# A change to a kernel

A Trainium2 kernel in raw Bass. Each change is traced through the code before it is run; then its result is given, and at the end why.

## The inputs

From the reference program:

~~~python
kernel_name = 'mk_flamingo_gated_d1_seqx_r8_3b58e6'
~~~

The reference program's inputs, by name, type and shape:

~~~text
x: float32 [8, 128, 512]
ctx_4096: float32 [8, 128, 512]
mask_BxSxS2_bk0: bool [8, 128, 128]
g_xattn: float32 [1]
g_ffn: float32 [1]
L0_xattn_position_bias: float32 [32, 128, 128]
L0_xattn_ln_weight: float32 [512]
L0_xattn_w_q: float32 [4096, 512]
L0_xattn_w_k: float32 [4096, 512]
L0_xattn_w_v: float32 [4096, 512]
L0_xattn_w_out: float32 [512, 4096]
L0_ffn_base_W: float32 [512, 512]
L0_ffn_gate_W: float32 [28, 512]
L0_ffn_lora_A: float32 [28, 8, 512]
L0_ffn_lora_B: float32 [28, 512, 8]
~~~

## The kernel

This version passes the check below.

~~~python
from contextlib import ExitStack
import concourse.bass as bass
from concourse import mybir
F32 = mybir.dt.float32
F32R = mybir.dt.float32r
U8 = mybir.dt.uint8
U32 = mybir.dt.uint32
ALU = mybir.AluOpType
ACT = mybir.ActivationFunctionType
AX = mybir.AxisListType
P = 128
B, S, D = 8, 128, 512
H, DH = 32, 128
E, R, TOP = 28, 8, 2
SCALING = 16 / R
EPS = 1e-5
NEG = -1e30
T = B * S
C = D // P
HP = 2
NPH = H // HP
HALF = T // 2
UNITS = HP * 2
BU = B // 2
QK = 2 * UNITS
VC = B // 2
PROJ = QK + VC
BANKS = 4
WQ, WK, WV, WO = range(4)
WN = C * HP * DH
ER = E * R
Q32 = 32
ERH = ER // 2
G = B // 2
LG = 256
def build(nc, x, ctx_t, weights, bias, mask, g_x, g_f, ln_w, out):
    ctx = ExitStack()
    with ctx:
        def sb(name, shape, dt=F32):
            return ctx.enter_context(nc.sbuf_tensor(name, shape, dt))
        def sem(name):
            return ctx.enter_context(nc.semaphore(name))
        def bank(name):
            return ctx.enter_context(nc.psum_tensor(name, [P, 512], F32))
        xt_hi, xt_lo = sb("xt_hi", [P, C, T], F32R), sb("xt_lo", [P, C, T], F32R)
        ct_hi, ct_lo = sb("ct_hi", [P, C, T], F32R), sb("ct_lo", [P, C, T], F32R)
        w_hi, w_lo = sb("w_hi", [P, 4, WN], F32R), sb("w_lo", [P, 4, WN], F32R)
        w_raw = sb("w_raw", [P, 4, WN])
        qt, kt = sb("qt", [P, HP, T]), sb("kt", [P, HP, T])
        v_sb = sb("v_sb", [P, B, HP * DH])
        at_hi, at_lo = sb("at_hi", [P, HP, T], F32R), sb("at_lo", [P, HP, T], F32R)
        acc = sb("acc", [P, B, D])
        bias_sb = sb("bias_sb", [P, HP, S])
        comb = sb("comb", [P, HP, B, S])
        mask_u8 = sb("mask_u8", [P, B, S], U8)
        mask_add = sb("mask_add", [P, B, S])
        row_any = sb("row_any", [P, B])
        probs = sb("probs", [P, UNITS, BU, S])
        probs_t = sb("probs_t", [P, 2, BU, S])
        neg_max, row_sum, row_scale = (sb(n, [P, UNITS, BU]) for n in ("neg_max", "row_sum", "row_scale"))
        ident = sb("ident", [P, P])
        lnw = sb("lnw", [P, D])
        gates = sb("gates", [P, 2])
        tanh_g = sb("tanh_g", [P, 2])
        stats = sb("stats", [P, B, 6])
        mean_var = sb("mean_var", [P, B, 2])
        pow_half = sb("pow_half", [P, B])
        var_e, rstd, newton = sb("var_e", [P, B]), sb("rstd", [P, B]), sb("newton", [P, B])
        rms = sb("rms", [P, B])
        shift = sb("shift", [P, B])
        warm = sb("warm", [P, 1])
        expert_id = sb("expert_id", [P, E])
        top_v, top_i, top_f = sb("top_v", [P, B, 8]), sb("top_i", [P, B, 8], U32), sb("top_f", [P, B, 8])
        gap, e_gap, gate1, gate2 = (sb(n, [P, B]) for n in ("gap", "e_gap", "gate1", "gate2"))
        pick1, pick2 = sb("pick1", [P, G, E]), sb("pick2", [P, G, E])
        hg = sb("hg", [P, G, ER])
        hgt_hi, hgt_lo = sb("hgt_hi", [ERH, 2, 2, P], F32R), sb("hgt_lo", [ERH, 2, 2, P], F32R)
        score_ps = [bank(f"score_ps{i}") for i in range(2)]
        turn_ps, pv_ps = bank("turn_ps"), bank("pv_ps")
        proj_ps = [bank(f"proj_ps{i}") for i in range(BANKS)]
        ctx_raw = [t[:, i, :] for t in (qt, kt) for i in range(HP)]
        xn = comb[:, :, :, :].rearrange("p h (a b) s -> p (h a) (b s)", b=D // S)
        xf = v_sb[:, :, :].rearrange("p (i n) d -> p i (n d)", n=2)
        result = probs[:, :, :, :].rearrange("p n b s -> p n (b s)")
        x_again = [w_raw[:, i // 2, (i % 2) * D:(i % 2 + 1) * D] for i in range(6)] + [qt[:, 0, i * D:(i + 1) * D] for i in range(2)]
        base_w = [w[:, 0:2, :].rearrange("p a (c n) -> p (a c) n", n=D) for w in (w_hi, w_lo)]
        lg_w = [w[:, 2, :].rearrange("p (c n) -> p c n", n=LG) for w in (w_hi, w_lo)]
        lb_w = [w[0:ERH, 3, :].rearrange("p (e n) -> p e n", n=D) for w in (w_hi, w_lo)]
        xn_ps = [score_ps[0], score_ps[1], turn_ps, pv_ps]
        at_last = (ct_hi, ct_lo)
        wo_last = (ct_hi[:, HP, :], ct_lo[:, HP, :])
        LAST = NPH - 1
        def half(t):
            return slice(t * HALF, (t + 1) * HALF)
        def lg_ps(i):
            return (turn_ps, pv_ps)[i % G // 2][:, (i % 2) * LG:(i % 2 + 1) * LG]
        hgt_ps = proj_ps[3][0:ERH, :].rearrange("p (i e s) -> p i e s", i=2, e=2)
        x_in = [sem(f"x_in{i}") for i in range(4)]
        ctx_in = [[sem(f"ctx_in{c}_{t}") for c in range(C)] for t in range(2)]
        w_in = [sem(f"w_in{k}") for k in range(4)]
        wk_half_in, wk_half_hi, wk_half_lo = sem("wk_half_in"), sem("wk_half_hi"), sem("wk_half_lo")
        bias_in, mask_in, small_in = sem("bias_in"), sem("mask_in"), sem("small_in")
        x2_in = [sem(f"x2_in{i}") for i in range(B)]
        stored = [sem(f"stored{i}") for i in range(UNITS)]
        w_hi_done = [sem(f"w_hi_done{k}") for k in range(4)]
        w_lo_done = [sem(f"w_lo_done{k}") for k in range(4)]
        ctx_hi_done, ctx_lo_done = sem("ctx_hi_done"), sem("ctx_lo_done")
        ident_zero, ident_done, pow_const, ids_done = sem("ident_zero"), sem("ident_done"), sem("pow_const"), sem("ids_done")
        dve_step = sem("dve_step")
        var_done, rstd0_done = sem("var_done"), sem("rstd0_done")
        xn_done, xt_turned = sem("xn_done"), sem("xt_turned")
        xt_hi_done, xt_lo_done = sem("xt_hi_done"), sem("xt_lo_done")
        acc_done = sem("acc_done")
        mask_done, comb_done, tanh_done = sem("mask_done"), sem("comb_done"), sem("tanh_done")
        proj_done, proj_copied = sem("proj_done"), sem("proj_copied")
        scores_done, biased, max_done = sem("scores_done"), sem("biased"), sem("max_done")
        exp_done, scaled, probs_done = sem("exp_done"), sem("scaled"), sem("probs_done")
        turned, turn_copied = sem("turned"), sem("turn_copied")
        pv_done, at_hi_done, at_split = sem("pv_done"), sem("at_hi_done"), sem("at_split")
        out_done, first_share = sem("out_done"), sem("first_share")
        resid_done, shift_done = sem("resid_done"), sem("shift_done")
        xf_done, xf_turned, xf_hi_done, xf_lo_done = sem("xf_done"), sem("xf_turned"), sem("xf_hi_done"), sem("xf_lo_done")
        logits_done, gap_done, e_gap_done = sem("logits_done"), sem("gap_done"), sem("e_gap_done")
        hg_done, hg_turned, hg_hi_done, hg_lo_done = sem("hg_done"), sem("hg_turned"), sem("hg_hi_done"), sem("hg_lo_done")
        ffn_done, final_done = sem("ffn_done"), sem("final_done")
        block = ctx.enter_context(nc.Block())
        @block.sync
        def _(sp):
            def load_w(k, p):
                sp.dma_start(w_raw[:, k, :], weights[p, k] if isinstance(p, int)
                             else weights[bass.ds(p, 1), k].rearrange("a p n -> p (a n)")).then_inc(w_in[k], 16)
            def load_x(i):
                sp.dma_start(acc[:, 2 * i:2 * i + 2, :], x[2 * i:2 * i + 2].rearrange("b s d -> s b d")).then_inc(x_in[i], 16)
            def load_ctx(c, t):
                sp.dma_start(ctx_raw[c][:, half(t)], ctx_t[c][:, half(t)]).then_inc(ctx_in[t][c], 16)
            sp.dma_start(w_raw[:, WK, 0:WN // 2], weights[0, WK][:, 0:WN // 2]).then_inc(wk_half_in, 16)
            load_ctx(0, 0)
            load_ctx(1, 0)
            sp.dma_start(w_raw[:, WK, WN // 2:WN], weights[0, WK][:, WN // 2:WN]).then_inc(w_in[WK], 16)
            load_ctx(2, 0)
            load_ctx(3, 0)
            for c in range(C):
                load_ctx(c, 1)
            load_x(0)
            load_x(1)
            load_w(WV, 0)
            load_x(2)
            load_x(3)
            sp.dma_start(lnw[:, :], ln_w.rearrange("(a n) -> a n", a=1).to_broadcast([P, D])).then_inc(small_in, 16)
            sp.dma_start(gates[:, 0:1], g_x.rearrange("(a n) -> a n", a=1).to_broadcast([P, 1])).then_inc(small_in, 16)
            sp.dma_start(gates[:, 1:2], g_f.rearrange("(a n) -> a n", a=1).to_broadcast([P, 1])).then_inc(small_in, 16)
            load_w(WQ, 0)
            sp.dma_start(mask_u8[:, :, :], mask.rearrange("b q k -> q b k")).then_inc(mask_in, 16)
            sp.dma_start(bias_sb[:, :, :], bias[0]).then_inc(bias_in, 16)
            load_w(WO, 0)
            def refill(p):
                for k in (WQ, WK, WV):
                    sp.wait_ge(w_lo_done[k], p + 1)
                    load_w(k, p + 1)
            def refill_out(p):
                sp.wait_ge(w_lo_done[WO], p + 1)
                load_w(WO, p + 1)
            with sp.Fori(0, NPH - 1) as p:
                refill(p)
                sp.wait_ge(comb_done, p * HP + HP)
                sp.dma_start(bias_sb[:, :, :], bias[bass.ds(p + 1, 1)].rearrange("a q h k -> q (a h) k")).then_inc(bias_in, 16)
                refill_out(p)
            refill(LAST)
            def load_x_again(i):
                sp.wait_ge(w_lo_done[i // 2], NPH + 1)
                sp.dma_start(x_again[i], x[i]).then_inc(x2_in[i], 16)
            for i in range(G):
                load_x_again(i)
            refill_out(LAST)
            for i in range(G, 6):
                load_x_again(i)
            sp.wait_ge(scores_done, UNITS * NPH)
            for i in range(6, B):
                sp.dma_start(x_again[i], x[i]).then_inc(x2_in[i], 16)
            for i in range(B):
                sp.wait_ge(final_done, i + 1)
                sp.dma_start(out[i], result[:, i % UNITS, :]).then_inc(stored[i % UNITS], 16)
            for s in stored:
                sp.wait_ge(s, 16 * (B // UNITS))
        @block.gpsimd
        def _(pool):
            pool.memset(ident[:, :], 0.0).then_inc(ident_zero, 1)
            pool.wait_ge(ident_zero, 1)
            pool.affine_select(out=ident[:, :], in_=ident[:, :], compare_op=ALU.not_equal, fill=1.0, base=0,
                               pattern=[[-1, P]], channel_multiplier=1).then_inc(ident_done, 1)
            pool.memset(pow_half[:, :], -0.5).then_inc(pow_const, 1)
            pool.iota(expert_id[:, :], pattern=[[1, E]], base=0, channel_multiplier=0,
                      allow_small_or_imprecise_dtypes=True).then_inc(ids_done, 1)
            def rest(k, p, hi=None, lo=None):
                hi, lo = (w_hi[:, k, :], w_lo[:, k, :]) if hi is None else (hi, lo)
                pool.wait_ge(w_hi_done[k], p + 1)
                pool.tensor_tensor(lo, w_raw[:, k, :], hi.bitcast(F32), ALU.subtract).then_inc(w_lo_done[k], 1)
            def add_mask(p, first):
                pool.wait_ge(bias_in, (p + 1) * 16)
                for j in range(HP):
                    if first:
                        pool.wait_ge(xt_turned, G + (j + 1) * (G // HP))
                    else:
                        pool.wait_ge(biased, (p - 1) * UNITS + (HP + j + 1))
                    pool.tensor_tensor(comb[:, j, :, :], mask_add[:, :, :],
                                       bias_sb[:, j:j + 1, :].to_broadcast([P, B, S]), ALU.add).then_inc(comb_done, 1)
            def inverse_root(n, v, r):
                pool.wait_ge(var_done, n)
                pool.tensor_tensor(r, v, pow_half[:, 0:G], ALU.pow).then_inc(rstd0_done, 1)
            pool.wait_ge(pow_const, 1)
            for g in range(2):
                at = slice(g * G, (g + 1) * G)
                inverse_root(2 * g + 1, var_e[:, at], rstd[:, at])
                inverse_root(2 * g + 2, var_e[:, at], rms[:, at])
            rest(WQ, 0)
            pool.wait_ge(mask_done, 1)
            add_mask(0, True)
            for k in (WK, WV):
                rest(k, 1)
            rest(WO, 0)
            with pool.Fori(1, LAST) as p:
                add_mask(p, False)
                for k in (WQ, WK, WV):
                    rest(k, p + 1)
                rest(WO, p)
            add_mask(LAST, False)
            rest(WQ, NPH)
            rest(WK, NPH)
            rest(WO, LAST, *wo_last)
            rest(WV, NPH)
            for g in range(2):
                at = slice(g * G, (g + 1) * G)
                inverse_root(5 + g, var_e[:, at], rstd[:, at])
                if g == 0:
                    rest(WO, NPH)
        @block.scalar
        def _(act):
            def lead(k, p, hi=None):
                act.wait_ge(w_in[k], (p + 1) * 16)
                act.activation(w_hi[:, k, :] if hi is None else hi, w_raw[:, k, :], ACT.Copy).then_inc(w_hi_done[k], 1)
            def copy_proj(p, n, i, dst):
                act.wait_ge(proj_done, p * PROJ + (n + 1))
                act.activation(dst, proj_ps[i][:, :], ACT.Copy).then_inc(proj_copied, 1)
            def q_or_k(m):
                u, t = m // 2, (qt, kt)[m % 2]
                return t[:, u % HP, (u // HP) * HALF:(u // HP + 1) * HALF]
            def v_dst(m):
                return v_sb[:, 2 * m:2 * m + 2, :].rearrange("p b d -> p (b d)")
            def exps(a, u):
                act.wait_ge(max_done, a * UNITS + (u + 1))
                for i in range(BU):
                    e = act.activation(probs[:, u, i, :], probs[:, u, i, :], ACT.Exp,
                                       bias=neg_max[:, u, i:i + 1], accum_out=row_sum[:, u, i:i + 1])
                e.then_inc(exp_done, 1)
            def lead_at(a, u, hi=at_hi):
                act.wait_ge(pv_done, a * UNITS + (u + 1))
                act.activation(hi[:, u % HP, half(u // HP)], pv_ps[:, :], ACT.Copy).then_inc(at_hi_done, 1)
            def lead_xt(i):
                act.wait_ge(xt_turned, i + 1)
                act.activation(xt_hi[:, :, i * P:(i + 1) * P], xn_ps[i % G][:, :].rearrange("p (c s) -> p c s", c=C),
                               ACT.Copy).then_inc(xt_hi_done, 1)
            act.wait_ge(pow_const, 1)
            act.activation(warm[:, :], pow_half[:, 0:1], ACT.Exp)
            def lead_ctx(c, t):
                act.wait_ge(ctx_in[t][c], 16)
                act.activation(ct_hi[:, c, half(t)], ctx_raw[c][:, half(t)], ACT.Copy).then_inc(ctx_hi_done, 1)
            act.wait_ge(wk_half_in, 16)
            act.activation(w_hi[:, WK, 0:WN // 2], w_raw[:, WK, 0:WN // 2], ACT.Copy).then_inc(wk_half_hi, 1)
            lead_ctx(0, 0)
            lead_ctx(1, 0)
            act.wait_ge(w_in[WK], 16)
            act.activation(w_hi[:, WK, WN // 2:WN], w_raw[:, WK, WN // 2:WN], ACT.Copy).then_inc(w_hi_done[WK], 1)
            lead_ctx(2, 0)
            lead_ctx(3, 0)
            for c in range(C):
                lead_ctx(c, 1)
            for m in range(2):
                copy_proj(0, m, m, q_or_k(2 * m + 1))
            lead(WV, 0)
            for m in range(2, UNITS):
                copy_proj(0, m, m, q_or_k(2 * m + 1))
            for m in range(2):
                copy_proj(0, UNITS + m, m, v_dst(m))
            act.wait_ge(small_in, 48)
            act.activation(tanh_g[:, :], gates[:, :], ACT.Tanh).then_inc(tanh_done, 1)
            lead(WQ, 0)
            lead_xt(0)
            lead_xt(1)
            copy_proj(0, UNITS + 2, 2, v_dst(2))
            lead_xt(2)
            lead_xt(3)
            copy_proj(0, UNITS + 3, 0, q_or_k(0))
            for i in range(G, B):
                lead_xt(i)
            for m in range(1, UNITS - 1):
                copy_proj(0, UNITS + 3 + m, m % 3, q_or_k(2 * m))
            act.wait_ge(proj_done, PROJ - 1)
            lead(WQ, 1)
            copy_proj(0, PROJ - 2, 0, q_or_k(2 * (UNITS - 1)))
            copy_proj(0, PROJ - 1, 3, v_dst(3))
            for k in (WK, WV):
                lead(k, 1)
            lead(WO, 0)
            def iteration(p):
                a = p - 1
                def chunk(n):
                    copy_proj(p, n, n % BANKS, q_or_k(n) if n < QK else v_dst(n - QK))
                exps(a, 0)
                chunk(0)
                exps(a, 1)
                chunk(1)
                chunk(2)
                exps(a, 2)
                chunk(3)
                lead_at(a, 0)
                exps(a, 3)
                chunk(4)
                chunk(5)
                lead_at(a, 1)
                chunk(6)
                chunk(7)
                if isinstance(p, int):
                    return
                chunk(QK)
                lead_at(a, 2)
                chunk(QK + 1)
                lead_at(a, 3)
                chunk(QK + 2)
                chunk(QK + 3)
                for k in (WQ, WK, WV):
                    lead(k, p + 1)
                act.wait_ge(out_done, p * B)
                lead(WO, p)
            with act.Fori(1, LAST) as p:
                iteration(p)
            iteration(LAST)
            def last_v(m):
                copy_proj(LAST, QK + m, m, v_dst(m))
            lead(WQ, NPH)
            lead(WK, NPH)
            last_v(0)
            lead_at(LAST - 1, 2)
            exps(LAST, 0)
            last_v(1)
            lead_at(LAST - 1, 3)
            last_v(2)
            exps(LAST, 1)
            last_v(3)
            lead(WO, LAST, wo_last[0])
            lead_at(LAST, 0, at_last[0])
            exps(LAST, 2)
            lead(WV, NPH)
            lead_at(LAST, 1, at_last[0])
            exps(LAST, 3)
            lead_at(LAST, 2, at_last[0])
            lead_at(LAST, 3, at_last[0])
            def norm_xf(i):
                act.wait_ge(shift_done, i // G + 1)
                if i >= G:
                    act.wait_ge(xf_turned, i - G + 1)
                act.activation(xf[:, i % G, :], acc[:, i, :], ACT.Identity, bias=shift[:, i:i + 1],
                               scale=rstd[:, i:i + 1]).then_inc(xf_done, 1)
            def lead_xf(i):
                act.wait_ge(xf_turned, i + 1)
                act.activation(xt_hi[:, :, i * P:(i + 1) * P], score_ps[i % 2][:, :].rearrange("p (c s) -> p c s", c=C),
                               ACT.Copy).then_inc(xf_hi_done, 1)
            def exp_gap(g):
                act.wait_ge(gap_done, g + 1)
                act.activation(e_gap[:, g * G:(g + 1) * G], gap[:, g * G:(g + 1) * G], ACT.Exp).then_inc(e_gap_done, 1)
            def lead_hg(n):
                act.wait_ge(hg_turned, n + 1)
                if n:
                    act.wait_ge(ffn_done, 2 * n)
                act.activation(hgt_hi[:, :, :, :], hgt_ps, ACT.Copy).then_inc(hg_hi_done, 1)
            for i in range(G):
                norm_xf(i)
            for i in range(G):
                lead_xf(i)
            act.wait_ge(first_share, B)
            lead(WO, NPH)
            norm_xf(G)
            exp_gap(0)
            for i in range(G + 1, B):
                norm_xf(i)
            for i in range(G, B):
                lead_xf(i)
            lead_hg(0)
            exp_gap(1)
            for n in range(1, B // 2):
                lead_hg(n)
        @block.vector
        def _(dve):
            steps = [0]
            def ordered(ins):
                steps[0] += 1
                ins.then_inc(dve_step, 1)
                dve.wait_ge(dve_step, steps[0])
            def refine(n, r, v, t):
                dve.wait_ge(rstd0_done, n)
                ordered(dve.tensor_tensor(t, r, r, ALU.mult))
                ordered(dve.scalar_tensor_tensor(out=t, in0=t, scalar=-0.5, in1=v, op0=ALU.mult, op1=ALU.mult))
                ordered(dve.scalar_tensor_tensor(out=r, in0=t, scalar=1.5, in1=r, op0=ALU.add, op1=ALU.mult))
            def variances(i0):
                for i in range(i0, i0 + G):
                    ordered(dve.bn_aggr(mean_var[:, i, :], stats[:, i, :]))
                dve.tensor_scalar(var_e[:, i0:i0 + G], mean_var[:, i0:i0 + G, 1], EPS, None, ALU.add).then_inc(var_done, 1)
            def rest_ctx(c, t):
                dve.wait_ge(ctx_hi_done, t * C + c + 1)
                dve.tensor_tensor(ct_lo[:, c, half(t)], ctx_raw[c][:, half(t)], ct_hi[:, c, half(t)].bitcast(F32),
                                  ALU.subtract).then_inc(ctx_lo_done, 1)
            def rest_w(k, at, hi_done, lo_done, p=0):
                dve.wait_ge(hi_done, p + 1)
                dve.tensor_tensor(w_lo[:, k, at], w_raw[:, k, at], w_hi[:, k, at].bitcast(F32), ALU.subtract).then_inc(lo_done, 1)
            rest_w(WK, slice(0, WN // 2), wk_half_hi, wk_half_lo)
            rest_ctx(0, 0)
            rest_ctx(1, 0)
            rest_w(WK, slice(WN // 2, WN), w_hi_done[WK], w_lo_done[WK])
            rest_ctx(2, 0)
            rest_ctx(3, 0)
            for c in range(C):
                rest_ctx(c, 1)
            def rest_xt(i, hi_done, lo_done, banks):
                dve.wait_ge(hi_done, i + 1)
                dve.tensor_tensor(xt_lo[:, :, i * P:(i + 1) * P], banks[i % len(banks)][:, :].rearrange("p (c s) -> p c s", c=C),
                                  xt_hi[:, :, i * P:(i + 1) * P].bitcast(F32), ALU.subtract).then_inc(lo_done, 1)
            def group(g):
                return slice(g * G, (g + 1) * G), range(g * G, (g + 1) * G)
            def x_stats(n):
                dve.wait_ge(x_in[n], 16)
                for i in (2 * n, 2 * n + 1):
                    st = dve.bn_stats(stats[:, i, :], acc[:, i, :])
                return st
            def rms_variances(g):
                at, _ = group(g)
                refine(2 * g + 1, rstd[:, at], var_e[:, at], newton[:, at])
                ordered(dve.tensor_tensor(newton[:, at], rstd[:, at], rstd[:, at], ALU.mult))
                ordered(dve.tensor_tensor(newton[:, at], newton[:, at], mean_var[:, at, 1], ALU.mult))
                dve.tensor_scalar(var_e[:, at], newton[:, at], EPS, None, ALU.add).then_inc(var_done, 1)
            def norm_x(g):
                at, tiles = group(g)
                refine(2 * g + 2, rms[:, at], var_e[:, at], newton[:, at])
                if g == 0:
                    dve.wait_ge(small_in, 48)
                def layer(i):
                    dve.tensor_scalar(acc[:, i, :], acc[:, i, :], mean_var[:, i, 0:1], rstd[:, i:i + 1],
                                      ALU.subtract, ALU.mult).then_inc(acc_done, 1)
                layer(tiles[0])
                for i in tiles:
                    if i + 1 in tiles:
                        layer(i + 1)
                    dve.wait_ge(acc_done, i + 1)
                    if g:
                        dve.wait_ge(xt_turned, i - G + 1)
                    dve.scalar_tensor_tensor(out=xn[:, i % G, :], in0=acc[:, i, :], scalar=rms[:, i:i + 1], in1=lnw[:, :],
                                             op0=ALU.mult, op1=ALU.mult).then_inc(xn_done, 1)
            x_stats(0)
            ordered(x_stats(1))
            variances(0)
            x_stats(2)
            rest_w(WV, slice(0, WN), w_hi_done[WV], w_lo_done[WV])
            rms_variances(0)
            ordered(x_stats(3))
            variances(G)
            norm_x(0)
            rms_variances(1)
            for i in range(G):
                rest_xt(i, xt_hi_done, xt_lo_done, xn_ps)
            norm_x(1)
            dve.wait_ge(mask_in, 16)
            dve.tensor_scalar(mask_add[:, :, :], mask_u8[:, :, :], 1.0, -NEG, ALU.subtract, ALU.mult).then_inc(mask_done, 1)
            for i in range(G, B):
                rest_xt(i, xt_hi_done, xt_lo_done, xn_ps)
            ordered(dve.tensor_reduce(row_any[:, :], mask_u8[:, :, :], AX.X, ALU.max))
            rest_w(WQ, slice(0, WN), w_hi_done[WQ], w_lo_done[WQ], 1)
            def add_bias(a, u):
                j, t = u % HP, u // HP
                dve.wait_ge(scores_done, a * UNITS + (u + 1))
                dve.wait_ge(comb_done, a * HP + (j + 1))
                dve.tensor_tensor(probs[:, u, :, :], score_ps[u % 2][:, :].rearrange("p (b s) -> p b s", b=BU),
                                  comb[:, j, t * BU:(t + 1) * BU, :], ALU.add).then_inc(biased, 1)
                dve.wait_ge(biased, a * UNITS + (u + 1))
                dve.tensor_reduce(neg_max[:, u, :], probs[:, u, :, :], AX.X, ALU.max, negate=True).then_inc(max_done, 1)
            def normalise(a, u):
                t = u // HP
                dve.wait_ge(exp_done, a * UNITS + (u + 1))
                dve.reciprocal(row_scale[:, u, :], row_sum[:, u, :]).then_inc(scaled, 1)
                dve.wait_ge(scaled, a * (2 * UNITS) + (2 * u + 1))
                dve.tensor_tensor(row_scale[:, u, :], row_scale[:, u, :], row_any[:, t * BU:(t + 1) * BU],
                                  ALU.mult).then_inc(scaled, 1)
                dve.wait_ge(scaled, a * (2 * UNITS) + (2 * u + 2))
                dve.tensor_tensor(probs[:, u, :, :], probs[:, u, :, :],
                                  row_scale[:, u, :].unsqueeze(2).to_broadcast([P, BU, S]), ALU.mult).then_inc(probs_done, 1)
            def turn_probs(a, u):
                dve.wait_ge(probs_done, a * UNITS + (u + 1))
                if u >= 2:
                    dve.wait_ge(pv_done, a * UNITS + (u - 1))
                for k in range(7):
                    dve.transpose(hg[0:32, :, 32*k:32*k+32], probs[0:32, u, :, 0:32])
                for q in range(0, S, Q32):
                    for k in range(0, S, Q32):
                        tr = dve.transpose(probs_t[k:k + Q32, u % 2, :, q:q + Q32], probs[q:q + Q32, u, :, k:k + Q32])
                tr.then_inc(turn_copied, 1)
            def copy_turned(a, u):
                dve.wait_ge(turned, u + 1)
                dve.tensor_copy(probs_t[:, u % 2, :, :], turn_ps[:, :].rearrange("p (b s) -> p b s", b=BU)).then_inc(turn_copied, 1)
            def rest_at(a, u, hi=at_hi, lo=at_lo):
                dve.wait_ge(at_hi_done, a * UNITS + (u + 1))
                to = (slice(0, P), u % HP, half(u // HP))
                dve.tensor_tensor(lo[to], pv_ps[:, :], hi[to].bitcast(F32), ALU.subtract).then_inc(at_split, 1)
            def add_out(a, b):
                dve.wait_ge(out_done, a * B + (b + 1))
                dve.tensor_tensor(acc[:, b, :], proj_ps[b % BANKS][:, :], acc[:, b, :], ALU.add).then_inc(acc_done, 1)
            def iteration(a):
                add_bias(a, 0)
                add_bias(a, 1)
                normalise(a, 0)
                turn_probs(a, 0)
                normalise(a, 1)
                add_bias(a, 2)
                turn_probs(a, 1)
                normalise(a, 2)
                add_bias(a, 3)
                rest_at(a, 0)
                turn_probs(a, 2)
                normalise(a, 3)
                turn_probs(a, 3)
                rest_at(a, 1)
                if isinstance(a, int):
                    return
                rest_at(a, 2)
                rest_at(a, 3)
                for b in range(B):
                    add_out(a, b)
            with dve.Fori(0, LAST - 1) as a:
                iteration(a)
            iteration(LAST - 1)
            dve.wait_ge(tanh_done, 1)
            dve.wait_ge(acc_done, B * LAST)
            def residual(i):
                dve.wait_ge(x2_in[i], 16)
                dve.scalar_tensor_tensor(out=acc[:, i, :], in0=acc[:, i, :], scalar=tanh_g[:, 0:1], in1=x_again[i],
                                         op0=ALU.mult, op1=ALU.add).then_inc(resid_done, 1)
            def last_out(i):
                dve.wait_ge(resid_done, i + 1)
                dve.wait_ge(out_done, (LAST - 1) * B + i + 1)
                dve.scalar_tensor_tensor(out=acc[:, i, :], in0=proj_ps[i % BANKS][:, :], scalar=tanh_g[:, 0:1],
                                         in1=acc[:, i, :], op0=ALU.mult, op1=ALU.add).then_inc(acc_done, 1)
            def statistics(i):
                dve.wait_ge(acc_done, B * LAST + i + 1)
                return dve.bn_stats(stats[:, i, :], acc[:, i, :])
            def second_norm(g):
                at = slice(g * G, (g + 1) * G)
                refine(5 + g, rstd[:, at], var_e[:, at], newton[:, at])
                dve.scalar_tensor_tensor(out=shift[:, at], in0=mean_var[:, at, 0], scalar=-1.0, in1=rstd[:, at],
                                         op0=ALU.mult, op1=ALU.mult).then_inc(shift_done, 1)
            def best(g):
                for i in range(g * G, (g + 1) * G):
                    dve.wait_ge(logits_done, i // 2 * 2 + 2)
                    m = dve.max(top_v[:, i, :], lg_ps(i)[:, ER:ER + E])
                ordered(m)
                at = slice(g * G, (g + 1) * G)
                dve.tensor_tensor(gap[:, at], top_v[:, at, 1], top_v[:, at, 0], ALU.subtract).then_inc(gap_done, 1)
                for i in range(g * G, (g + 1) * G):
                    m = dve.max_index(top_i[:, i, :], top_v[:, i, :], lg_ps(i)[:, ER:ER + E])
                ordered(m)
                ordered(dve.tensor_copy(top_f[:, at, :], top_i[:, at, :]))
            def gate(g):
                at = slice(g * G, (g + 1) * G)
                dve.wait_ge(e_gap_done, g + 1)
                ordered(dve.tensor_scalar(gate1[:, at], e_gap[:, at], 1.0, 1.0 / SCALING, ALU.add, ALU.mult))
                ordered(dve.reciprocal(gate1[:, at], gate1[:, at]))
                ordered(dve.tensor_tensor(gate2[:, at], gate1[:, at], e_gap[:, at], ALU.mult))
                for i in range(g * G, (g + 1) * G):
                    dve.tensor_scalar(pick1[:, i % G, :], expert_id[:, :], top_f[:, i, 0:1], gate1[:, i:i + 1], ALU.is_equal, ALU.mult)
                    m = dve.tensor_scalar(pick2[:, i % G, :], expert_id[:, :], top_f[:, i, 1:2], gate2[:, i:i + 1],
                                          ALU.is_equal, ALU.mult)
                ordered(m)
                ordered(dve.tensor_tensor(pick1[:, :, :], pick1[:, :, :], pick2[:, :, :], ALU.add))
                for i in range(g * G, (g + 1) * G):
                    if g:
                        dve.wait_ge(hg_turned, (i - G) // 2 + 1)
                    dve.tensor_tensor(hg[:, i % G, :].rearrange("p (e r) -> p e r", r=R),
                                      lg_ps(i)[:, 0:ER].rearrange("p (e r) -> p e r", r=R),
                                      pick1[:, i % G, :].unsqueeze(2).to_broadcast([P, E, R]), ALU.mult).then_inc(hg_done, 1)
            def rest_hg(n):
                dve.wait_ge(hg_hi_done, n + 1)
                dve.tensor_tensor(hgt_lo[:, :, :, :], hgt_ps, hgt_hi[:, :, :, :].bitcast(F32),
                                  ALU.subtract).then_inc(hg_lo_done, 1)
            def finish(i):
                dve.wait_ge(ffn_done, i + 1)
                if i >= UNITS:
                    dve.wait_ge(stored[i % UNITS], 16 * (i // UNITS))
                dve.scalar_tensor_tensor(out=result[:, i % UNITS, :], in0=proj_ps[i % 3][:, :], scalar=tanh_g[:, 1:2],
                                         in1=acc[:, i, :], op0=ALU.mult, op1=ALU.add).then_inc(final_done, 1)
            def last_rest(u):
                rest_at(LAST, u, *at_last)
            def out_and_statistics(i):
                last_out(i)
                return statistics(i)
            def rest_xf(i):
                rest_xt(i, xf_hi_done, xf_lo_done, score_ps)
            rest_at(LAST - 1, 2)
            add_bias(LAST, 0)
            rest_at(LAST - 1, 3)
            normalise(LAST, 0)
            add_bias(LAST, 1)
            copy_turned(LAST, 0)
            normalise(LAST, 1)
            residual(0)
            add_bias(LAST, 2)
            last_rest(0)
            copy_turned(LAST, 1)
            normalise(LAST, 2)
            residual(1)
            add_bias(LAST, 3)
            last_rest(1)
            residual(2)
            normalise(LAST, 3)
            copy_turned(LAST, 2)
            residual(3)
            out_and_statistics(0)
            last_rest(2)
            out_and_statistics(1)
            copy_turned(LAST, 3)
            out_and_statistics(2)
            last_rest(3)
            ordered(out_and_statistics(3))
            variances(0)
            residual(4)
            second_norm(0)
            for i in range(5, B):
                residual(i)
            out_and_statistics(4)
            rest_xf(0)
            rest_xf(1)
            out_and_statistics(5)
            rest_xf(2)
            rest_xf(3)
            out_and_statistics(6)
            ordered(out_and_statistics(7))
            variances(G)
            second_norm(1)
            dve.wait_ge(ids_done, 1)
            best(0)
            gate(0)
            for i in range(G, B):
                rest_xf(i)
            rest_hg(0)
            best(1)
            finish(0)
            finish(1)
            rest_hg(1)
            gate(1)
            finish(2)
            finish(3)
            for n in (2, 3):
                rest_hg(n)
                finish(2 * n)
                finish(2 * n + 1)
        @block.tensor
        def _(pe):
            def split_product(o, lhs, rhs, terms, each=None, start=True, stop=True):
                for n in range(terms):
                    if each:
                        each(n)
                    for m, (l, r) in enumerate(((0, 0), (1, 0), (0, 1))):
                        mm = pe.matmul(o, lhs(l, n), rhs(r, n), start=(start and n == 0 and m == 0),
                                       stop=(stop and n == terms - 1 and m == 2))
                return mm
            w2, xt2, ct2, at2 = (w_hi, w_lo), (xt_hi, xt_lo), (ct_hi, ct_lo), (at_hi, at_lo)
            def q_or_k(m, i, each=None):
                u, k, act2 = m // 2, (WQ, WK)[m % 2], (xt2, ct2)[m % 2]
                j = u % HP
                mm = split_product(proj_ps[i][:, :], lambda s, c: w2[s][:, k, c * HP * DH + j * DH:c * HP * DH + (j + 1) * DH],
                                   lambda s, c: act2[s][:, c, half(u // HP)], C, each)
                mm.then_inc(proj_done, 1)
            def v_one(b, i):
                return split_product(proj_ps[i][:, (b % 2) * HP * DH:(b % 2 + 1) * HP * DH],
                                     lambda s, c: ct2[s][:, c, b * P:(b + 1) * P],
                                     lambda s, c: w2[s][:, WV, c * HP * DH:(c + 1) * HP * DH], C)
            def v_pair(m, i):
                v_one(2 * m, i)
                v_one(2 * m + 1, i).then_inc(proj_done, 1)
            def scores(a, u):
                j, t = u % HP, u // HP
                if u >= 2:
                    pe.wait_ge(biased, a * UNITS + (u - 1))
                for i in range(BU):
                    b = t * BU + i
                    mm = pe.matmul(score_ps[u % 2][:, i * S:(i + 1) * S], qt[:, j, b * S:(b + 1) * S], kt[:, j, b * S:(b + 1) * S],
                                   start=True, stop=True)
                mm.then_inc(scores_done, 1)
            def turn(a, u):
                pe.wait_ge(probs_done, a * UNITS + (u + 1))
                for i in range(BU):
                    mm = pe.transpose(turn_ps[:, i * S:(i + 1) * S], probs[:, u, i, :], ident[:, :])
                mm.then_inc(turned, 1)
            def pv(a, u):
                j, t = u % HP, u // HP
                pe.wait_ge(turn_copied, a * UNITS + (u + 1))
                if u:
                    pe.wait_ge(at_split, a * UNITS + u)
                for i in range(BU):
                    b = t * BU + i
                    mm = pe.matmul(pv_ps[:, i * S:(i + 1) * S], v_sb[:, b, j * DH:(j + 1) * DH], probs_t[:, u % 2, i, :],
                                   start=True, stop=True)
                mm.then_inc(pv_done, 1)
            def out_proj(p, b, opens=False):
                pe.wait_ge(at_split, p * UNITS - (HP if b < BU else 0))
                if b < BANKS:
                    pe.wait_ge(proj_copied, p * PROJ + (QK + b + 1))
                else:
                    pe.wait_ge(acc_done, p * B + (b + 1 - BANKS))
                mm = split_product(proj_ps[b % BANKS][:, :], lambda s, j: at2[s][:, j, b * P:(b + 1) * P],
                                   lambda s, j: w2[s][:, WO, j * D:(j + 1) * D], HP, stop=not opens)
                mm.then_inc(first_share if opens else out_done, 1)
            def last_out(b):
                pe.wait_ge(at_split, NPH * UNITS - (HP if b < BU else 0))
                mm = split_product(proj_ps[b % BANKS][:, :], lambda s, j: at_last[s][:, j, b * P:(b + 1) * P],
                                   lambda s, j: wo_last[s][:, j * D:(j + 1) * D], HP, start=False)
                mm.then_inc(out_done, 1)
            def turn_xn(i):
                pe.wait_ge(xn_done, i + 1)
                if i >= G:
                    pe.wait_ge(xt_lo_done, i - G + 1)
                for c in range(C):
                    mm = pe.transpose(xn_ps[i % G][:, c * P:(c + 1) * P], xn[:, i % G, c * P:(c + 1) * P], ident[:, :])
                mm.then_inc(xt_turned, 1)
            def k_pieces(t):
                def wait(c):
                    if t == 0 and c == 0:
                        pe.wait_ge(wk_half_lo, 1)
                    if t == 0 and c == 2:
                        pe.wait_ge(w_lo_done[WK], 1)
                    pe.wait_ge(ctx_lo_done, t * C + c + 1)
                return wait
            for m in range(UNITS):
                q_or_k(2 * m + 1, m, k_pieces(m // HP) if m % HP == 0 else None)
            pe.wait_ge(ident_done, 1)
            pe.wait_ge(w_lo_done[WV], 1)
            for m in range(3):
                pe.wait_ge(proj_copied, m + 1)
                v_one(2 * m, m)
                if m == 2:
                    turn_xn(0)
                    turn_xn(1)
                v_one(2 * m + 1, m).then_inc(proj_done, 1)
            turn_xn(2)
            turn_xn(3)
            pe.wait_ge(proj_copied, UNITS)
            v_one(6, 3)
            pe.wait_ge(w_lo_done[WQ], 1)
            pe.wait_ge(xt_lo_done, G)
            pe.wait_ge(proj_copied, UNITS + 1)
            q_or_k(0, 0)
            turn_xn(4)
            turn_xn(5)
            def turn_rows(c):
                if c == 2:
                    turn_xn(6)
                    turn_xn(7)
            pe.wait_ge(proj_copied, UNITS + 2)
            q_or_k(2, 1, turn_rows)
            pe.wait_ge(proj_copied, UNITS + 3)
            pe.wait_ge(xt_lo_done, B)
            q_or_k(4, 2)
            pe.wait_ge(proj_copied, UNITS + 4)
            q_or_k(6, 0)
            v_one(7, 3).then_inc(proj_done, 1)
            def iteration(p):
                a = p - 1
                def chunk(n):
                    if n < BANKS:
                        pe.wait_ge(acc_done, (p - 1) * B + (B - BANKS + n + 1))
                    else:
                        pe.wait_ge(proj_copied, p * PROJ + (n - BANKS + 1))
                    if n == 0:
                        pe.wait_ge(w_lo_done[WQ], p + 1)
                    if n == 1:
                        pe.wait_ge(w_lo_done[WK], p + 1)
                    if n == QK:
                        pe.wait_ge(w_lo_done[WV], p + 1)
                    return q_or_k(n, n % BANKS) if n < QK else v_pair(n - QK, n % BANKS)
                pe.wait_ge(proj_copied, p * PROJ - 1)
                scores(a, 0)
                scores(a, 1)
                chunk(0)
                chunk(1)
                scores(a, 2)
                chunk(2)
                scores(a, 3)
                pe.wait_ge(proj_copied, p * PROJ)
                chunk(3)
                pv(a, 0)
                chunk(4)
                chunk(5)
                pv(a, 1)
                chunk(6)
                chunk(7)
                if isinstance(p, int):
                    return chunk
                chunk(QK)
                pv(a, 2)
                chunk(QK + 1)
                pv(a, 3)
                chunk(QK + 2)
                chunk(QK + 3)
                pe.wait_ge(w_lo_done[WO], p)
                for b in range(B):
                    out_proj(p, b)
            with pe.Fori(1, LAST) as p:
                iteration(p)
            chunk = iteration(LAST)
            chunk(QK)
            pv(LAST - 1, 2)
            pe.wait_ge(proj_copied, LAST * PROJ + QK)
            scores(LAST, 0)
            chunk(QK + 1)
            pv(LAST - 1, 3)
            scores(LAST, 1)
            chunk(QK + 2)
            turn(LAST, 0)
            chunk(QK + 3)
            scores(LAST, 2)
            pe.wait_ge(proj_copied, NPH * PROJ)
            pv(LAST, 0)
            pe.wait_ge(w_lo_done[WO], LAST)
            out_proj(LAST, 0, True)
            turn(LAST, 1)
            out_proj(LAST, 1, True)
            scores(LAST, 3)
            pv(LAST, 1)
            out_proj(LAST, 2, True)
            out_proj(LAST, 3, True)
            turn(LAST, 2)
            pe.wait_ge(w_lo_done[WO], NPH)
            last_out(0)
            pv(LAST, 2)
            last_out(1)
            turn(LAST, 3)
            last_out(2)
            pv(LAST, 3)
            last_out(3)
            for b in range(BANKS, B):
                out_proj(LAST, b, True)
            def turn_xf(i):
                pe.wait_ge(xf_done, i + 1)
                if i >= 2:
                    pe.wait_ge(xf_lo_done, i - 1)
                for c in range(C):
                    mm = pe.transpose(score_ps[i % 2][:, c * P:(c + 1) * P], xf[:, i % G, c * P:(c + 1) * P], ident[:, :])
                mm.then_inc(xf_turned, 1)
            def rows(i):
                return lambda s, c: xt2[s][:, c, i * P:(i + 1) * P]
            def logits(i):
                pe.wait_ge(xf_lo_done, i + 1)
                if i >= G:
                    pe.wait_ge(hg_done, G)
                else:
                    pe.wait_ge(at_split, NPH * UNITS)
                split_product(lg_ps(i), rows(i), lambda s, c: lg_w[s][:, c, :], C).then_inc(logits_done, 1)
            def base(i):
                if i >= 3:
                    pe.wait_ge(final_done, i - 2)
                else:
                    pe.wait_ge(acc_done, B * LAST + BANKS + i + 1)
                pe.wait_ge(xf_lo_done, i + 1)
                o = proj_ps[i % 3][:, :]
                for c in range(C):
                    for m, (l, r) in enumerate(((0, 0), (1, 0), (0, 1))):
                        pe.matmul(o, rows(i)(l, c), base_w[r][:, c, :], start=(c == 0 and m == 0), stop=False)
            def turn_hg(n):
                pe.wait_ge(hg_done, 2 * n + 2)
                if n:
                    pe.wait_ge(hg_lo_done, n)
                for i in range(2):
                    for e in range(2):
                        mm = pe.transpose(hgt_ps[:, i, e, :], hg[:, (2 * n + i) % G, e * ERH:(e + 1) * ERH], ident[:, :])
                mm.then_inc(hg_turned, 1)
            def lora(i):
                pe.wait_ge(hg_lo_done, i // 2 + 1)
                o = proj_ps[i % 3][:, :]
                for e in range(2):
                    for m, (l, r) in enumerate(((0, 0), (1, 0), (0, 1))):
                        mm = pe.matmul(o, (hgt_hi, hgt_lo)[l][:, i % 2, e, :], lb_w[r][:, e, :], start=False, stop=(e == 1 and m == 2))
                mm.then_inc(ffn_done, 1)
            last_out(4)
            turn_xf(0)
            turn_xf(1)
            last_out(5)
            turn_xf(2)
            turn_xf(3)
            for k in (WQ, WK, WV):
                pe.wait_ge(w_lo_done[k], NPH + 1)
            last_out(6)
            last_out(7)
            for i in range(G):
                logits(i)
            base(0)
            base(1)
            for i in range(G, B):
                turn_xf(i)
            turn_hg(0)
            base(2)
            for i in range(G, B):
                logits(i)
            pe.wait_ge(w_lo_done[WO], NPH + 1)
            lora(0)
            lora(1)
            turn_hg(1)
            base(3)
            lora(2)
            lora(3)
            base(4)
            base(5)
            turn_hg(2)
            base(6)
            lora(4)
            lora(5)
            turn_hg(3)
            base(7)
            lora(6)
            lora(7)
def kernel(**inputs):
    import numpy as np
    import concourse.bacc as bacc
    from concourse.bass_utils import run_bass_kernel_spmd
    a = {k: np.asarray(v) for k, v in inputs.items()}
    def by_phase(w):
        return w.reshape(NPH, HP, DH, C, P).transpose(0, 4, 3, 1, 2).reshape(NPH, P, WN)
    weights = np.zeros((NPH + 1, 4, P, WN), np.float32)
    for k, name in ((WQ, "w_q"), (WK, "w_k"), (WV, "w_v")):
        weights[:NPH, k] = by_phase(a["L0_xattn_" + name])
    weights[:NPH, WO] = a["L0_xattn_w_out"].reshape(D, NPH, HP, DH).transpose(1, 3, 2, 0).reshape(NPH, P, HP * D)
    base = a["L0_ffn_base_W"].T.reshape(C, P, D).transpose(1, 0, 2).reshape(P, 2, WN)
    weights[NPH, 0:2] = base.transpose(1, 0, 2)
    lg = np.zeros((D, LG), np.float32)
    lg[:, :ER] = a["L0_ffn_lora_A"].reshape(ER, D).T
    lg[:, ER:ER + E] = a["L0_ffn_gate_W"].T
    weights[NPH, 2] = lg.reshape(C, P, LG).transpose(1, 0, 2).reshape(P, WN)
    lb = a["L0_ffn_lora_B"].transpose(0, 2, 1).reshape(2, ERH, D)
    weights[NPH, 3, :ERH] = lb.transpose(1, 0, 2).reshape(ERH, WN)
    arrays = {
        "x": a["x"],
        "ctx_t": np.ascontiguousarray(a["ctx_4096"].reshape(T, D).T).reshape(C, P, T),
        "weights": weights,
        "bias": np.ascontiguousarray(a["L0_xattn_position_bias"].reshape(NPH, HP, S, S).transpose(0, 2, 1, 3)),
        "mask": np.ascontiguousarray(a["mask_BxSxS2_bk0"]),
        "g_x": a["g_xattn"], "g_f": a["g_ffn"], "ln_w": a["L0_xattn_ln_weight"],
    }
    nc = bacc.Bacc("TRN2", target_bir_lowering=False, num_devices=1)
    args = [nc.dram_tensor("in_" + n, v.shape, mybir.dt.from_np(v.dtype), kind="ExternalInput").ap() for n, v in arrays.items()]
    out = nc.dram_tensor("out", (B, S, D), F32, kind="ExternalOutput").ap()
    build(nc, *args, out)
    r = run_bass_kernel_spmd(nc, [{"in_" + n: v for n, v in arrays.items()}], core_ids=[0])
    return r.results[0]["out"]
~~~

## The check

Each version is built for the chip and then run in the instruction-level simulator with its race detector on. The run must end, and the outputs must be finite and agree with the reference within bounds. A version can fail by a data race, a semaphore race, a deadlock, NaN or inf, wrong values, a read of memory that it has not written, or a refusal by the build. The simulator fills memory that was never written with NaN and refuses most reads of bytes that still belong to an earlier tile.

## Change 1, to the kernel above

~~~diff
--- before.py
+++ after.py
@@ -90,6 +90,8 @@
         at_last = (ct_hi, ct_lo)
         wo_last = (ct_hi[:, HP, :], ct_lo[:, HP, :])
         LAST = NPH - 1
+        def pv_bank(a, u):
+            return pv_ps if isinstance(a, int) and a == LAST else (pv_ps, turn_ps)[u % 2]
         def half(t):
             return slice(t * HALF, (t + 1) * HALF)
         def lg_ps(i):
@@ -254,7 +256,7 @@
                 e.then_inc(exp_done, 1)
             def lead_at(a, u, hi=at_hi):
                 act.wait_ge(pv_done, a * UNITS + (u + 1))
-                act.activation(hi[:, u % HP, half(u // HP)], pv_ps[:, :], ACT.Copy).then_inc(at_hi_done, 1)
+                act.activation(hi[:, u % HP, half(u // HP)], pv_bank(a, u)[:, :], ACT.Copy).then_inc(at_hi_done, 1)
             def lead_xt(i):
                 act.wait_ge(xt_turned, i + 1)
                 act.activation(xt_hi[:, :, i * P:(i + 1) * P], xn_ps[i % G][:, :].rearrange("p (c s) -> p c s", c=C),
@@ -324,8 +326,8 @@
                 chunk(QK)
                 lead_at(a, 2)
                 chunk(QK + 1)
+                chunk(QK + 2)
                 lead_at(a, 3)
-                chunk(QK + 2)
                 chunk(QK + 3)
                 for k in (WQ, WK, WV):
                     lead(k, p + 1)
@@ -506,7 +508,7 @@
             def rest_at(a, u, hi=at_hi, lo=at_lo):
                 dve.wait_ge(at_hi_done, a * UNITS + (u + 1))
                 to = (slice(0, P), u % HP, half(u // HP))
-                dve.tensor_tensor(lo[to], pv_ps[:, :], hi[to].bitcast(F32), ALU.subtract).then_inc(at_split, 1)
+                dve.tensor_tensor(lo[to], pv_bank(a, u)[:, :], hi[to].bitcast(F32), ALU.subtract).then_inc(at_split, 1)
             def add_out(a, b):
                 dve.wait_ge(out_done, a * B + (b + 1))
                 dve.tensor_tensor(acc[:, b, :], proj_ps[b % BANKS][:, :], acc[:, b, :], ALU.add).then_inc(acc_done, 1)
@@ -523,8 +525,8 @@
                 rest_at(a, 0)
                 turn_probs(a, 2)
                 normalise(a, 3)
+                rest_at(a, 1)
                 turn_probs(a, 3)
-                rest_at(a, 1)
                 if isinstance(a, int):
                     return
                 rest_at(a, 2)
@@ -692,17 +694,21 @@
                 mm.then_inc(scores_done, 1)
             def turn(a, u):
                 pe.wait_ge(probs_done, a * UNITS + (u + 1))
+                if u == 0:
+                    pe.wait_ge(at_split, a * UNITS)
                 for i in range(BU):
                     mm = pe.transpose(turn_ps[:, i * S:(i + 1) * S], probs[:, u, i, :], ident[:, :])
                 mm.then_inc(turned, 1)
             def pv(a, u):
                 j, t = u % HP, u // HP
                 pe.wait_ge(turn_copied, a * UNITS + (u + 1))
-                if u:
+                if isinstance(a, int) and a == LAST:
                     pe.wait_ge(at_split, a * UNITS + u)
+                elif u >= 2:
+                    pe.wait_ge(at_split, a * UNITS + (u - 1))
                 for i in range(BU):
                     b = t * BU + i
-                    mm = pe.matmul(pv_ps[:, i * S:(i + 1) * S], v_sb[:, b, j * DH:(j + 1) * DH], probs_t[:, u % 2, i, :],
+                    mm = pe.matmul(pv_bank(a, u)[:, i * S:(i + 1) * S], v_sb[:, b, j * DH:(j + 1) * DH], probs_t[:, u % 2, i, :],
                                    start=True, stop=True)
                 mm.then_inc(pv_done, 1)
             def out_proj(p, b, opens=False):
@@ -802,8 +808,8 @@
                 chunk(QK)
                 pv(a, 2)
                 chunk(QK + 1)
+                chunk(QK + 2)
                 pv(a, 3)
-                chunk(QK + 2)
                 chunk(QK + 3)
                 pe.wait_ge(w_lo_done[WO], p)
                 for b in range(B):
~~~

### Trace

**Step 1. The hunks in order.**
- `pv_bank(a, u)` is new. It gives `pv_ps` for the integer phase LAST (15), otherwise `(pv_ps, turn_ps)[u % 2]`.
- `lead_at` reads `pv_bank` on ScalarE.
- In ScalarE's looped `iteration`, `chunk(QK + 2)` now precedes `lead_at(a, 3)`. This touches `proj_copied`, `v_sb` and `at_hi`.
- `rest_at` reads `pv_bank` on VectorE.
- In VectorE's `iteration`, `rest_at(a, 1)` now precedes `turn_probs(a, 3)`. This touches `at_split` and `turn_copied`.
- `turn` gains a wait on `at_split` at `a * UNITS` for u == 0.
- `pv` keeps `at_split >= a*UNITS + u` for LAST, now also at u = 0. In other phases it waits for `a*UNITS + u - 1` from u = 2 on. Its output is `pv_bank`.
- In TensorE's looped `iteration`, `chunk(QK + 2)` now precedes `pv(a, 3)`.

**Step 2. Which bank does each phase choose?** In the loops `a` is a loop value or an expression such as `p - 1`, so `isinstance(a, int)` is false and u = 0, 1, 2, 3 give pv, turn, pv, turn. For the integer `LAST - 1` = 14 the comparison with LAST fails, so it alternates too. Phase 15 always gets `pv_ps`. All three engines call the same function with matching arguments: `lead_at(LAST - 1, 2)`, `rest_at(LAST - 1, 2)` and `pv(LAST - 1, 2)` agree, and the u = 3 calls agree as well. Both banks are [P, 512] F32, so shapes and legality are unchanged.

**Step 3. Is `turn_ps` free at its first use, `pv(0, 1)`?** Its earlier contents are `xn_ps[2]`, written by `turn_xn(2)` and `turn_xn(6)` and last read by `rest_xt(6)`. TensorE executes `pe.wait_ge(xt_lo_done, B)` before `q_or_k(4, 2)`, ahead of the loop. That wait covers VectorE's read, which itself follows ScalarE's read through `xt_hi_done`.

**Step 4. Reuse of the two banks inside a phase.** UNITS = 4. For a = 0, `pv(0,2)` waits `at_split >= 1`, so `rest_at(0,0)` has finished with `pv_ps`, and `lead_at(0,0)` finished before that. `pv(0,3)` waits `at_split >= 2`, so `rest_at(0,1)` has finished with `turn_ps`. For a = 7 the values are 29 and 30, by the same pairing. Across phases, `out_proj(p, b)` for b >= 4 waits `at_split >= p * UNITS`, which with p = a + 1 covers all four units of a. So `pv(a+1,0)` and `pv(a+1,1)` need no wait of their own.

**Step 5. The hand-over to phase 15.** `pv(14,3)` leaves data in `turn_ps`. `turn(LAST, 0)` transposes into the same bank, and its new wait is `at_split >= 60`. Fifteen phases of four units give exactly 60, the last from `rest_at(LAST - 1, 3)`. On VectorE that call precedes `normalise(LAST, 0)`, on which the turn depends anyway, so there is no cycle. `pv(LAST, 0)` waits for 60 as well and then `pv_ps` is free.

**Step 6. Does the VectorE swap create a cycle?** `rest_at(a,1)` needs `at_hi_done` at a*4+2, from `lead_at(a,1)`, which needs `pv(a,1)`. That needs `turn_copied >= a*4+2`, from `turn_probs(a,1)`, already issued. ScalarE reaches `lead_at(a,1)` after `exps(a,3)`, whose `max_done` comes from the earlier `add_bias(a,3)`, and after chunks 4 and 5, which TensorE issues before `pv(a,1)`. Nothing there needs `turn_probs(a,3)`. `probs_t[:, 1]` is still guarded by `pv_done >= a*4+2`. No deadlock appears.

**Step 7. Does the moved `chunk(QK + 2)` wait for something later?** QK = 8, so n = 10 and the bank is 2. TensorE waits `proj_copied >= p*12 + 7`, the copy of chunk 6, which ScalarE makes before `chunk(QK)`. ScalarE's count order stays 8, 9, 10, 11, so the `proj_copied` and `proj_done` numbers still match, and the swap is matched on both engines. Progress is intact.

**Step 8. What does the moved ScalarE copy overwrite?** `chunk(10)` calls `copy_proj(p, 10, 2, v_dst(2))`, and `v_dst(2)` is `v_sb[:, 4:6, :]`. `pv(a, u)` reads `v_sb[:, b, j * DH:(j + 1) * DH]` with `b = t * BU + i`. For u = 3, j = 1 and t = 1, so b runs 4, 5, 6, 7. So `pv(a,3)` reads batches 4 and 5 of phase a, the bytes this copy replaces with phase p = a + 1.

Before the change, ScalarE ran `lead_at(a, 3)` first, and its `act.wait_ge(pv_done, a * UNITS + (u + 1))` kept the copy behind `pv(a,3)`. That wait now comes after the copy. `copy_proj` itself waits only `proj_done >= p*12 + 11`.

**Step 9. Does anything else order the two?** Take p = 1, a = 0. TensorE finishes chunk 10 and raises `proj_done` to 23. It then issues `pv(0,3)`, which waits `turn_copied >= 4` and `at_split >= 2`. ScalarE, past `lead_at(0,2)` (`pv_done >= 3`) and chunk 9, waits `proj_done >= 23` and writes `v_sb[:, 4:6, :]`.

In one direction, no ScalarE wait before the copy needs `pv_done >= 4`. In the other, `turn_copied` 4 comes from `turn_probs(0,3)` and `at_split` 2 from `rest_at(0,1)`, and both depend only on ScalarE work well before this copy. TensorE's first wait reaching that copy's `proj_copied` is later still, in `out_proj`. The write and the read are unordered in both directions. The Trainium skill's overview says engines run in parallel and synchronise only through semaphores, so this is a real hazard.

The neighbours hold. `chunk(8)` and `chunk(9)` write batches 0 to 3, last read by `pv(a,1)`, and ScalarE passed `lead_at(a,1)` before them. `chunk(11)` writes batches 6 and 7 after `lead_at(a,3)`. The tail outside the loop keeps `last_v(2)` after `lead_at(LAST - 1, 3)`, so only loop trips p = 1 to 14 carry the fault.

**Step 10. Weighing.** The `turn_ps` alternation closes through `at_split`, and no cycle or count error was found. The remaining fault is in `v_sb[:, 4:6, :]`: ScalarE's write against the `pv(a,3)` reads, from the first loop trip. If the copy lands first, phase a's probabilities multiply phase a+1's values, giving finite wrong numbers. With the race detector on, the unordered pair itself should be reported first, at p = 1. The forecast is a data race.

Verdict before the run: it fails with a data race (chance of passing: 3 in 100).

### Result

The version failed with a data race.

~~~text
RaceCondition: Single-core race (core 0)
WRITE(v_sb) without proper synchronization with prior op READ(v_sb) which is PE instruction #421, but this WRITE is only synchronized with PE instructions through #420.
Prior Instruction I-1893 :  PE Matmult wait:S[at_split]>=R[PE_tmp_1706] out=[dt.float32@turn_ps_set:[[512, 128], [1, 128]]] in=[dt.float32@probs_t_set+512:[[1024, 128], [1, 128]], dt.float32@v_sb_set+1152:[[2048, 128], [1, 128]]] start_tensor_calc=True stop_tensor_calc=True tile_size=(128, 128) tile_position=(0, 0) 
Current Instruction I-412 : ACT Activation wait:S[proj_done]>=R[Activation_tmp_409] out=[dt.float32@v_sb_set+1024:[[2048, 128], [1, 512]]] in=[dt.float32@proj_ps2_set:[[512, 128], [1, 512]], 0, 1, 0] func=ActivationFunctionType.Copy  update:S[proj_copied]++1
~~~

## Trying a fix

Steps 8 and 9 found this: I-412 is ScalarE's copy to `v_dst(2)`, offset 1024, and I-1893 a `pv(a, 3)` matmul reading `v_sb` at 1152. The copy needs `pv_done` first; restoring ScalarE's order supplies it through `lead_at(a, 3)`, leaving TensorE's swap intact.

~~~diff
--- before.py
+++ after.py
@@ -327,6 +327,6 @@
                 lead_at(a, 2)
                 chunk(QK + 1)
+                lead_at(a, 3)
                 chunk(QK + 2)
-                lead_at(a, 3)
                 chunk(QK + 3)
                 for k in (WQ, WK, WV):
~~~

ScalarE again waits for `pv_done` at `a * UNITS + 4` before overwriting batches 4 and 5. TensorE still computes `chunk(QK + 2)` before `pv(a, 3)`; that chunk waits only for chunk 6's copy, and `pv(a, 3)` does not wait for chunk 10's copy, so no cycle forms. `chunk(QK + 3)` needs chunk 7's copy, already past. Counts and copy order are unchanged. A hidden fault in the bank alternation remains the main, small risk. Chance of passing: 93 in 100.

The patched version passed the check.

The run confirms that `lead_at(a, 3)` ahead of `chunk(QK + 2)` on ScalarE is enough; the patched version was not run on a chip. The patch cures the fault. It gives up only ScalarE's part of the swap, and with it the overlap of that copy with `pv(a, 3)`. From the code, restoring TensorE's order instead would also do, through `proj_done`. No run tested the bank alternation or the VectorE swap alone.

## Why change 1 failed

The deciding rule, from the code and the message, is that the write must wait for the last read of the old contents. Before the change the bytes were protected twice: `lead_at(a, 3)` held ScalarE, and TensorE issued `pv(a, 3)` ahead of chunk 10, so `proj_done` came after those reads. Either order suffices. A chip would be exposed as well; wrong values there are possible, not run.

The trace in hindsight. The forecast was right, and the message confirms steps 8 and 9. Step 8 is incomplete: it credits only `lead_at(a, 3)`, while TensorE's former order also protected the bytes. The patched version keeps the `turn_ps` alternation, the new `at_split` waits, the VectorE swap and TensorE's earlier chunk 10, which settles the doubts of steps 3 to 6 as far as the simulator goes. Step 7's matched swap is no longer matched: ScalarE has its old order back, and the run still ends. The trace named no second fault, and none showed.

To carry over. When a producer's chunk is moved ahead of a reader on matched queues, check which buffer the chunk's copy refills, and whether a semaphore that the copying engine has waited on by then is raised after the last read of the old contents.
